# A change to a kernel

A Trainium2 kernel in raw Bass. Each change is traced through the code before it is run; then its result is given, and at the end why.

## The inputs

The reference program's inputs, by name, type and shape:

~~~text
x: float32 [3125, 768]
src: int32 [53125]
dst: int32 [53125]
L0_gnn_W1: float32 [768, 2048]
L0_gnn_att_src1: float32 [4, 512]
L0_gnn_att_dst1: float32 [4, 512]
L0_gnn_b1: float32 [2048]
L0_gnn_W2: float32 [2048, 768]
L0_gnn_att_src2: float32 [1, 768]
L0_gnn_att_dst2: float32 [1, 768]
L0_gnn_b2: float32 [768]
L0_mix_w_qkv: float32 [2304, 768]
L0_mix_w_proj: float32 [768, 768]
L0_mix_b_proj: float32 [768]
L0_mix_proj_mat: float32 [256, 64]
L0_ffn_Wr: float32 [768, 8]
L0_ffn_br: float32 [8]
L0_ffn_W1: float32 [8, 768, 192]
L0_ffn_b1: float32 [8, 192]
L0_ffn_W2: float32 [8, 192, 768]
L0_ffn_b2: float32 [8, 768]
L0_ffn_ln_g: float32 [768]
L0_ffn_ln_b: float32 [768]
~~~

## The kernel

This version passes the check below. Parts that the changes do not touch are left out, as marked.

~~~python
from contextlib import ExitStack, nullcontext
import concourse.bass as bass
from concourse import mybir
F32 = mybir.dt.float32
F32R = mybir.dt.float32r
I32 = mybir.dt.int32
ALU = mybir.AluOpType
ACT = mybir.ActivationFunctionType
AX = mybir.AxisListType
P = 128
N = 3125
NT = (N + P - 1) // P
NP = NT * P
LAST = N - (NT - 1) * P
D = 768
KC = D // P
HEADS = 12
DH = D // HEADS
M = 256
VW = DH + 1
MIX_EPS = 1e-4
LN_EPS = 1e-5
GH = 4
# ... lines 24 to 26 left out
TW = 32
# ... lines 28 to 31 left out
SLOTS = 5
CAP = SLOTS * P
BIG = 1.0e30
NEXP = 8
BLOCK = 16
SG = 16
SH = SG // 2
QUAD = GH * SH
# ... lines 40 to 46 left out
CTXW = HEADS * 2 * VW
MIXW = CTXW + NT * HEADS
# ... lines 49 to 74 left out
class Pool:
# ... lines 76 to 94 left out
    def sb(self, name, shape, dt=F32):
        return self.stack.enter_context(self.nc.sbuf_tensor(f"{self.tag}_{name}", shape, dt))
    def sb2(self, name, shape, dt=F32):
        return [self.sb(f"{name}{b}", shape, dt) for b in range(2)]
    def bank(self, name):
        return self.stack.enter_context(self.nc.psum_tensor(f"{self.tag}_{name}", [P, 512], F32))
    def sem(self, name):
        s = self.stack.enter_context(self.nc.semaphore(f"{self.tag}_{name}"))
        self.sems.append(s.num)
        Pool.live.add(s.num)
        return s
    def sem2(self, name):
        return [self.sem(f"{name}{b}") for b in range(2)]
# ... lines 108 to 115 left out
        mm = pe.matmul(out, x_lo[k], w_hi[k], start=False, stop=(last and k == n - 1))
# ... lines 117 to 123 left out
        mm = pe.matmul(out, x_lo[k], w_hi[k], start=False, stop=(k == n - 1))
# ... lines 125 to 146 left out
class EdgeRanges:
    NB = EP // BLOCK
    ROWS = 120
    PARTS = 4
    KEYS = 5
    def __init__(self, nc, io, dram, keep, t):
        self.io, self.dram, self.keep = io, dram, keep
# ... lines 154 to 161 left out
        self.at, self.blk = t.sb("at", [P, KEYS], I32), t.sb("blk", [P, KEYS, BLOCK], I32)
# ... lines 163 to 258 left out
def phase_q(nc, io, dram, keep):
# ... lines 260 to 263 left out
    GT = P // SG
    DST = slice(AL1 + GH, TROW1)
    HALF = ((0, 384), (384, 384))
    with Pool(nc, "q") as s:
# ... lines 268 to 455 left out
        def _(dve):
# ... lines 457 to 505 left out
            def diag(t):
# ... lines 507 to 511 left out
                dve.tensor_scalar(keep["diag"][:, t * HEADS:(t + 1) * HEADS].rearrange("p (g e i) -> p g e i", e=2, i=2),
                                  dsum[:, :].rearrange("p (g i e) -> p g e i", i=2, e=2),
                                  -0.5 * DH ** -0.5, None, ALU.mult).then_inc(diag_done, 1)
# ... lines 515 to 622 left out
def mix_keys(nc, io, dram, keep, merged):
    WK = 2 * D
    RING = 21
    SETS = NP // TW
    SLOT = 6
    FIRST = 2 * P - SG
    GT = P // SG
    ZW = 6 * QUAD
# ... lines 631 to 635 left out
    with Pool(nc, tag) as s:
# ... lines 637 to 640 left out
        acc, ones = s.sb("acc", [P, CTXW]), s.sb("ones", [P, P])
# ... lines 642 to 646 left out
        gemm, dash, cx = [s.bank(f"gemm{i}") for i in range(2)], [s.bank(f"dash{i}") for i in range(2)], s.bank("cx")
        xt_in, c_in, mix_out = s.sem2("xt_in"), s.sem("c_in"), s.sem("mix_out")
        (ones_set, acc_set, vsum_set, run_set, gemm_full, kc_done, vc_done, kt_full, kth_done, ktl_done, sq_done, dsum_done, kd_done,
         dash_full, mx_done, nr_done, exp_done, rmax_done, dgm_done, top_full, top_done, run_done, neg_done, rd_done, sc_done,
         alpha_done, vs_done, vsum_done, cx_full, acc_done, eps_full, eps_done) = (s.sem(n) for n in (
             "ones_set", "acc_set", "vsum_set", "run_set", "gemm_full", "kc_done", "vc_done", "kt_full", "kth_done", "ktl_done",
             "sq_done", "dsum_done", "kd_done", "dash_full", "mx_done", "nr_done", "exp_done", "rmax_done", "dgm_done",
             "top_full", "top_done", "run_done", "neg_done", "rd_done", "sc_done", "alpha_done", "vs_done", "vsum_done",
# ... lines 655 to 675 stand in the diff
            stage = [rows[:, 2 * SLOT + b, 0:384] for b in range(SR)]
        else:
            stage = [s.sb(f"stage{b}", [P, 384])[:, :] for b in range(SR)]
        staged, whi_done, wlo_done = [s.sem(f"staged{b}") for b in range(SR)], s.sem("whi_done"), s.sem("wlo_done")
        JOBS = [(k, 384 * c) for c in range(4) for k in range(KC)]
        blk = s.block()
        PARTS = ((0, 0, 0, P), (1, 1, 0, P), (2, 0, 0, P // 2), (2, 1, P // 2, P // 2))
        def place(u, i):
            return (SLOT * u + i) % RING
# ... lines 685 to 690 stand in the diff
        @blk.sync
        def _(sp):
            with sp.If(mine(sp)):
                def load_weights(n, m):
                    for n in range(n, m):
                        k, o = JOBS[n]
                        if n >= SR:
                            sp.wait_ge(wlo_done, n - SR + 1)
                        sp.dma_start(stage[n % SR], io["wqkvT"][k * P:(k + 1) * P, D + o:D + o + 384]).then_inc(staged[n % SR], 16)
# ... lines 700 to 702 left out
                    for buf, n in ((xt_h, "xt_h"), (xt_l, "xt_l")):
                        sp.dma_start(buf[t % 2][:, :, :].rearrange("p k n -> p (k n)").bitcast(F32), dram[n][t, :, :]).then_inc(xt_in[t % 2], 16)
# ... lines 705 to 711 stand in the diff
                                     io["near"][:, bass.ds(lo, 2 * FIRST)].rearrange("s (c p) -> c s p", c=2)[:, :, 0:P]).then_inc(e_in[b], 16)
                        sp.dma_start(e[b][3 * g + 2:3 * g + 3, :, :].rearrange("a s (c p) -> a s c p", c=2)[:, :, :, SH:P // 2],
                                     io["near"][:, bass.ds(lo + P, P - SG)].rearrange("(a s) (c p) -> a s c p", a=1, c=2)).then_inc(e_in[b], 16)
                    if part < 2:
                        sp.dma_start(e[b][2:24:3, part, :].rearrange("g (c p) -> g c p", c=2)[:, :, 0:SH],
# ... lines 717 to 726 stand in the diff
                        for c in range(2):
# ... lines 728 to 743 stand in the diff
                    for c, half, a, n in PARTS:
                        sp.dma_start(mid[a:a + n, c, :], io["group_mid"][half * SH:half * SH + SH].partition_broadcast(n)).then_inc(c_in, 16)
                for t in range(NT + 2):
                    for quarter in range(4):
# ... lines 748 to 750 left out
                            load_ald(t)
# ... lines 752 to 764 stand in the diff
                for i, n in enumerate(("pj_h", "pj_l")):
# ... lines 766 to 768 left out
        def _(pool):
            with pool.If(mine(pool)):
                pool.memset(ones[:, :], 1.0).then_inc(ones_set, 1)
                pool.memset(vsum[:, :], 0.0).then_inc(vsum_set, 1)
                if merged:
                    bound = pool.alloc_register("k_bound")
                    pool.reg_mov(bound, NP - 1)
                def gathers(u):
                    t, i = u // 4, u % 4
                    if u == 2:
                        pool.wait_ge(wlo_done, 4 * KC)
                    pool.wait_ge(pick_done, t + 1)
                    pool.sem_inc(gather_go, 1)
                    freed = 0
                    for n in range(SLOT):
                        over = SLOT * u + n - RING
                        if over >= 0 and over // SLOT + 1 > freed:
                            freed = over // SLOT + 1
                            pool.wait_ge(num_full, freed)
# ... lines 788 to 802 left out
                for t in range(NT + 1):
                    for quarter in range(4):
# ... lines 805 to 807 left out
                        if merged and 0 <= u < SETS:
                            gathers(u)
        @blk.scalar
        def _(act):
# ... lines 812 to 821 stand in the diff
                        act.wait_ge(dsum_done, t)
                        act.wait_ge(kt_full, 2 * t)
                    act.activation(k_row[:, 384 * c:384 * c + 384], gemm[c][:, 0:384], ACT.Copy).then_inc(kc_done, 1)
                def v_copy(t, c):
# ... lines 826 to 829 left out
                    act.activation(vh, gemm[c][:, 0:384].rearrange("p (h d) -> p h d", d=DH), ACT.Copy).then_inc(vc_done, 1)
# ... lines 831 to 850 left out
                def scales(t):
# ... lines 852 to 856 left out
                    if t >= 2:
                        act.wait_ge(acc_done, 4 * (t - 2) + 4)
# ... lines 859 to 870 stand in the diff
                        k, o = JOBS[n]
                        act.wait_ge(staged[n % SR], 16 * (n // SR + 1))
                        act.activation(w_hi[:, k, o:o + 384], stage[n % SR], ACT.Copy).then_inc(whi_done, 1)
                weights_high(0)
                for t in range(NT + 2):
                    for quarter in range(4):
                        u = set_of(t, quarter)
                        if u is not None and u >= 1:
                            result(u - 1)
                        if u is not None:
                            weights(u)
                        if t == 0 and quarter < 3:
# ... lines 883 to 892 stand in the diff
                            scales(t - 1)
# ... lines 894 to 902 left out
        def _(dve):
            with dve.If(mine(dve)):
# ... lines 905 to 937 left out
                    dve.tensor_scalar(dgm[:, :], keep["ident"][:, :], rmax[:, 0:1], None, ALU.mult).then_inc(dgm_done, 1)
# ... lines 939 to 972 left out
                def diag(t):
# ... lines 974 to 981 left out
                def indices(t):
                    b = t % 2
                    if t == 0:
                        dve.wait_ge(c_in, 96)
                    dve.wait_ge(ids_full, t + 1)
                    if t >= 2:
                        dve.wait_ge(other_done, 3 * (t - 1))
                    src = cx[:, 0:24].rearrange("p (s g c) -> p s c g", s=4, g=2)
                    dst = cx[:, 24:48].rearrange("p (s g c) -> p s c g", s=4, g=2)
                    dve.tensor_scalar(rel[b][:, :].rearrange("p (s c g) -> p s c g", s=4, c=3), dst, -float(t * P), None,
                                      ALU.add).then_inc(rel_done, 1)
                    dve.wait_ge(rel_done, t + 1)
                    dve.tensor_tensor(rel[b][:, :], rel[b][:, :], offs[:, :], ALU.subtract).then_inc(cen_done, 1)
                    dve.wait_ge(cen_done, t + 1)
                    if t:
                        dve.wait_ge(pick_done, t)
                    dve.tensor_tensor(far[:, :], rel[b][:, :], rel[b][:, :], ALU.mult).then_inc(sqr_done, 1)
                    dve.wait_ge(sqr_done, t + 1)
                    dve.tensor_scalar(far[:, :], far[:, :], 0.25 * SG * SG, float(FAR) if t else 0.0, ALU.is_gt, ALU.mult).then_inc(far_done, 1)
                    dve.wait_ge(far_done, t + 1)
                    dve.tensor_tensor(pick[t % 3][:, :].rearrange("p (s c g) -> p s c g", s=4, c=3), src,
                                      far[:, :].rearrange("p (s c g) -> p s c g", s=4, c=3), ALU.add).then_inc(pick_done, 1)
# ... lines 1004 to 1016 left out
                def logits(u):
                    t, i = u // 4, u % 4
                    dve.wait_ge(rows_in[i], 16 * SLOT * (u // 4 + 1))
                    dve.wait_ge(pen_done, t + 1)
                    if u >= 2:
                        dve.wait_ge(num_full, u - 1)
                    z = wt[u % 2][:, :]
                    head = min(SLOT, RING - place(u, 0))
                    for a, n in ((0, head), (head, SLOT - head)):
                        if n:
                            p0 = place(u, a)
                            ins = dve.tensor_tensor(
                                z[:, QUAD * a:QUAD * (a + n)].rearrange("p (n h d) -> p n h d", h=GH, d=SH),
                                rows[:, p0:p0 + n, AL1:AL1 + GH].unsqueeze(3).to_broadcast([P, n, GH, SH]),
# ... lines 1031 to 1047 stand in the diff
                    dve.tensor_scalar(dg[:, :], keep["ident"][:, :], mcol[:, 0:1], None, ALU.mult).then_inc(dg_done, 1)
# ... lines 1049 to 1055 stand in the diff
                        dve.wait_ge(rden_done, u)
                    for i in range(2):
                        dve.tensor_scalar(den[:, i:i + 1], num[i][:, 384:385], 1e-16, None, ALU.add).then_inc(den_done, 1)
                    dve.wait_ge(den_done, 2 * u + 2)
# ... lines 1060 to 1065 stand in the diff
                    dve.wait_ge(whi_done, n + 1)
                    dve.tensor_tensor(w_lo[:, k, o:o + 384], stage[n % SR], w_hi[:, k, o:o + 384].bitcast(F32),
                                      ALU.subtract).then_inc(wlo_done, 1)
                if merged:
                    indices(0)
                    penalty(0)
                for t in range(NT + 2):
                    for quarter in range(4):
                        u, nx = set_of(t, quarter), next_set(t, quarter)
# ... lines 1075 to 1082 left out
                        if nx is not None:
                            logits(nx)
                        if quarter == 3 and 1 <= t <= NT:
# ... lines 1086 to 1099 stand in the diff
                        if quarter == 3:
                            if 1 <= t <= NT:
                                scale_values(t - 1)
                            if t < NT:
                                diag(t)
                if merged:
                    denominator(SETS - 1)
                av = acc[:, :].rearrange("p (h a d) -> p h a d", a=2, d=VW)
                dve.wait_ge(eps_full, 2)
                dve.wait_ge(acc_done, 4 * NT)
# ... lines 1110 to 1117 left out
        def _(pe):
            with pe.If(mine(pe)):
# ... lines 1120 to 1146 left out
                def contexts(t, i):
                    if i == 0:
                        pe.wait_ge(vs_done, 2 * t + 2)
# ... lines 1150 to 1155 stand in the diff
                                       v[t % 2][:, h * VW:(h + 1) * VW], start=True, stop=True)
                    mm.then_inc(cx_full, 1)
                def spread_max(t):
                    pe.wait_ge(dgm_done, t + 1)
# ... lines 1160 to 1194 stand in the diff
                        pe.wait_ge(out_done, 2 * u)
                    w = wt[u % 2]
                    for half in range(2):
# ... lines 1198 to 1209 left out
                    mm.then_inc(num_full, 1)
                pe.wait_ge(ones_set, 1)
                for t in range(NT + 2):
                    for quarter in range(4):
                        u, w = set_of(t, quarter), next_set(t, quarter)
                        if u is not None:
                            edge_spread(u)
                        if t >= 2 and quarter < 2:
                            contexts(t - 2, 2 * quarter)
                        if t < NT:
# ... lines 1220 to 1237 stand in the diff
                pe.wait_ge(vsum_done, NT)
                for i in range(2):
                    pe.matmul(dash[i][:, 0:384], ones[:, :], vsum[:, 384 * i:384 * i + 384], start=True, stop=True).then_inc(eps_full, 1)
def setup(nc, io, keep, s):
    keep["ident"] = s.sb("ident", [P, P])
    keep["ranges"], keep["longest"] = s.sb("ranges", [1, 2 * P], I32), s.sb("longest", [1, 2], I32)
    keep["rows_in"] = [[s.stack.enter_context(nc.semaphore(f"rows_in{n}_{b}")) for b in range(4)] for n in range(2)]
    keep["rows_in_general"] = [s.stack.enter_context(nc.semaphore(f"rows_in_general{n}")) for n in range(2)]
# ... lines 1246 to 1263 left out
    keep["diag"], keep["lo16"] = s.sb("diag", [P, NT * HEADS]), s.sb("lo16", [1, 2 * P], I32)
# ... lines 1265 to 1281 left out
def phase_f(nc, io, dram, keep):
    with Pool(nc, "f") as s:
        w_hi, w_lo = s.sb("w_hi", [P, KC, HID], F32R), s.sb("w_lo", [P, KC, HID], F32R)
        ident = keep["ident"]
# ... lines 1286 to 1296 left out
        SR = 12
# ... lines 1298 to 1437 left out
        SR = 16
# ... lines 1439 to 1552 left out
def aggregate_general(nc, io, dram, keep, layer):
    H = GH if layer == 1 else 1
    HD = H * TW
    TROW = TROW1 if layer == 1 else TROW2
# ... lines 1557 to 1561 left out
    with Pool(nc, f"x{layer}") as s:
        ids, pick, ones = s.sb("ids", [P, NP]), s.sb("pick", [P, 2 * GH]), s.sb("ones", [P, P])
        e, rows = s.sb("e", [P, 2, SLOTS], I32), s.sb("rows", [P, SLOTS, TROW])
        ald, own = s.sb("ald", [P, HD]), s.sb("own", [HD, TROW])
        mask, pen = s.sb("mask", [P, SLOTS, TW]), s.sb("pen", [P, SLOTS, TW])
        z, zmax, wt = s.sb("z", [P, SLOTS, HD]), s.sb("zmax", [P, HD]), s.sb("wt", [P, SLOTS, HD])
        mcol, zs, mrun, m2, shrink, scale, den, rden = (s.sb(n, [HD, 1]) for n in (
            "mcol", "zs", "mrun", "m2", "shrink", "scale", "den", "rden"))
        junk, dg = s.sb("junk", [HD, 2 * GH]), s.sb("dg", [HD, HD])
        acc, outb = s.sb("acc", [HD, D + 1]), s.sb("outb", [HD, D])
        res, bias = s.sb("res", [TW, D]), s.sb("bias", [TW, D])
        zt, mrow = s.bank("zt"), s.bank("mrow")
        num = [s.bank(f"num{i}") for i in range(2)]
        rows_in = keep["rows_in_general"][layer - 1]
# ... lines 1576 to 1685 left out
                    chain(dve.tensor_scalar(dg[:, :], keep["ident"][0:HD, 0:HD], m2[:, 0:1], None, ALU.mult))
# ... lines 1687 to 1718 left out
        def _(pe):
            with pe.If(too_long(pe)):
                pe.wait_ge(ones_set, 1)
                def group(at, n, T):
# ... lines 1723 to 1727 left out
                    for c in range(SLOTS):
                        for i, (a, o, w) in enumerate(HALF):
                            mm = pe.matmul(num[i][0:HD, 0:w], wt[:, c, :], rows[:, c, o:o + w], start=(c == 0),
                                           stop=(c == SLOTS - 1))
                            if c == SLOTS - 1:
                                mm.then_inc(num_full, 1)
                groups(pe, lambda T: None, group, lambda T, n: None)
def mix_out(nc, io, dram, keep, merged):
    GR = P // TW
    S = GR * SLOTS
    RING = 32
    XR = 5
    HALF = ((0, 384), (384, D + 1 - 384))
    SUMMED = ((0, 1), (2,), (3,), (4,), (), ())
# ... lines 1742 to 1748 stand in the diff
        mx, nb, rdn = s.sb("mx", [P, 2]), s.sb2("nb", [P, HEADS]), s.sb("rdn", [P, HEADS])
        att, at = s.sb2("att", [P, D]), s.sb("at", [P, KC, P])
        x = [s.sb(f"x{i}", [P, D]) for i in range(XR)]
# ... lines 1752 to 1758 stand in the diff
         att_done, atr_full, at_done, proj_full, res_done) = (s.sem(n) for n in (
             "eps_set", "bias_done", "xb_done", "dash_full", "mx_done", "nb_done", "exp_done", "turn_full", "qpa_done",
             "qpd_done", "num_full", "rdn_done", "att_done", "atr_full", "at_done", "proj_full", "res_done"))
        if merged:
            ramp, ones = s.sb("ramp", [P, P]), s.sb("ones", [P, P])
            e = [s.sb(f"e{b}", [P, 2, S], I32) for b in range(4)]
            rows = s.sb("rows", [P, RING, TROW2])
            ald, own = s.sb2("ald", [P, P]), s.sb2("own", [P, TROW2])
            rel = s.sb("rel", [P, SLOTS, GR])
            other, z = s.sb("other", [P, SLOTS, GR, TW]), s.sb("z", [P, SLOTS, GR, TW])
            wt = s.sb2("wt", [P, SLOTS, GR, TW])
            zmax, dg = s.sb("zmax", [P, P]), s.sb("dg", [P, P])
            mcol, zs, zself, m2, dself, den, rden = (s.sb(n, [P, 1]) for n in ("mcol", "zs", "zself", "m2", "dself", "den", "rden"))
            wself = s.sb2("wself", [P, 1])
            acc = s.sb("acc", [P, D + 1])
            zbank = s.bank("zbank")
            out_b = [s.bank(f"out{i}") for i in range(2)]
            ramp_in, e_in = s.sem("ramp_in"), [s.sem(f"e_in{b}") for b in range(4)]
            ald_in, own_in, rows_in = s.sem2("ald_in"), s.sem2("own_in"), keep["rows_in"][1]
            (ones_set, gather_go, rel_done, other_done, z1_done, z2_done, z3_done, zmax_done, zt_full, mcol_done, zs_done,
             zself_done, m2_done, dg_done, dself_done, mrow_full, shift_done, wself_done, wt_done, slot_done, acc_done,
             den_done, rden_done, out_done) = (s.sem(n) for n in (
                 "ones_set", "gather_go", "rel_done", "other_done", "z1_done", "z2_done", "z3_done", "zmax_done", "zt_full",
# ... lines 1782 to 1788 stand in the diff
        def place(h, c):
            return (S * h + GR * c) % RING
        @blk.sync
        def _(sp):
            with sp.If(mine(sp)):
                def load_q(t):
                    if t >= 2:
                        sp.wait_ge(dash_full, 6 * (t - 1))
                    for buf, src in ((qt_h, "qt_h"), (qt_l, "qt_l")):
                        sp.dma_start(buf[t % 2][:, :, :].rearrange("p k n -> p (k n)").bitcast(F32),
                                     dram[src][t, :, :]).then_inc(q_in[t % 2], 16)
# ... lines 1800 to 1803 left out
                def load_edges(h):
                    if h >= 4:
                        sp.wait_ge(z1_done, h - 3)
                    for k in range(GR):
                        lo = sp.value_load(keep["ranges"][0:1, 2 * (GR * h + k):2 * (GR * h + k) + 1], min_val=0, max_val=EP)
                        sp.dma_start(e[h % 4][:, :, k * SLOTS:(k + 1) * SLOTS],
                                     io["edges"][:, bass.ds(lo, CAP)].rearrange("s (p c) -> p s c", c=SLOTS)).then_inc(e_in[h % 4], 16)
                def load_own(h):
                    if h >= 2:
                        sp.wait_ge(acc_done, 2 * (h - 1))
                    sp.dma_start(ald[h % 2][:, :], dram["ald2"][h * P:(h + 1) * P, :].rearrange("d h -> (d h)").partition_broadcast(P)).then_inc(ald_in[h % 2], 16)
                    sp.dma_start(own[h % 2][:, :], tab[h * P:(h + 1) * P, :]).then_inc(own_in[h % 2], 16)
                def store(t):
                    if merged:
                        sp.wait_ge(out_done, t + 1)
# ... lines 1819 to 1840 stand in the diff
                    if t + 2 < NT:
                        load_q(t + 2)
# ... lines 1843 to 1848 stand in the diff
                    sp.wait_ge(stored[i], 16 * ((NT - i + XR - 1) // XR))
        @blk.gpsimd
        def _(pool):
            with pool.If(mine(pool)):
                pool.memset(eps[:, :], MIX_EPS).then_inc(eps_set, 1)
                if merged:
                    pool.memset(ones[:, :], 1.0).then_inc(ones_set, 1)
                def gathers(h):
                    pool.wait_ge(e_in[h % 4], 16 * GR * (h // 4 + 1))
# ... lines 1858 to 1919 left out
                        edge_exps(t)
# ... lines 1921 to 1927 stand in the diff
                    dve.wait_ge(dash_full, 6 * t + g + 1)
                    if t or g:
                        dve.wait_ge(nb_done, 6 * t + g)
                    dve.tensor_reduce(mx[:, :], dash[g % 2][:, :].rearrange("p (e m) -> p e m", m=M), AX.X,
# ... lines 1932 to 1936 left out
                    dve.scalar_tensor_tensor(out=nb[t % 2][:, 2 * g:2 * g + 2], in0=mx[:, :], scalar=-1.0,
                                             in1=diag[:, o:o + 2], op0=ALU.mult, op1=ALU.add).then_inc(nb_done, 1)
# ... lines 1939 to 2018 left out
                    dve.tensor_scalar(dg[:, :], keep["ident"][:, :], m2[:, 0:1], None, ALU.mult).then_inc(dg_done, 1)
# ... lines 2020 to 2073 left out
        def _(pe):
            with pe.If(mine(pe)):
# ... lines 2076 to 2081 left out
                def turns(t, g):
# ... lines 2083 to 2087 left out
                    for i in range(4):
                        mm = pe.transpose(turn[:, i * P:(i + 1) * P], qp[:, 2 * g * M + i * P:2 * g * M + (i + 1) * P], keep["ident"][:, :])
# ... lines 2090 to 2096 stand in the diff
                    for a, h in enumerate(group_heads(g)):
                        for m in range(2):
                            c = (h % 4) * VW
                            mm = pe.matmul(num[:, c:c + VW], qpt[g % 2][:, (2 * a + m) * P:(2 * a + m + 1) * P],
                                           ctx[:, (2 * h + m) * VW:(2 * h + m + 1) * VW], start=(m == 0), stop=(m == 1),
                                           skip_group_check=True)
                    mm.then_inc(num_full, 1)
                def att_turns(t, i):
# ... lines 2105 to 2110 left out
                    for j in range(3):
                        k = 3 * i + j
                        mm = pe.transpose(pj[:, j * P:(j + 1) * P], att[t % 2][:, k * P:(k + 1) * P], keep["ident"][:, :])
# ... lines 2114 to 2120 stand in the diff
                        pe.wait_ge(res_done, 2 * t + 1)
                    for k in range(KC):
                        mm = pe.matmul(pj[:, 0:384], at[:, k, :], w[:, k, 384 * c:384 * c + 384], start=(k == 0), stop=(k == KC - 1))
                    mm.then_inc(proj_full, 1)
                def edge_turn(h):
                    pe.wait_ge(zmax_done, h + 1)
                    if h:
                        pe.wait_ge(shift_done, h)
                    pe.transpose(zbank[:, 0:P], zmax[:, :], keep["ident"][:, :]).then_inc(zt_full, 1)
# ... lines 2130 to 2169 left out
def phase_route(nc, io, dram, keep, moe):
    XR, S, PAD, LP, WT = 3, 3, 16, 4, 64
    JOBS = [(e, c) for e in range(NEXP) for c in range(2)]
    w2_h, w2_l = moe["w2_h"], moe["w2_l"]
    with Pool(nc, "r") as s:
# ... lines 2175 to 2180 left out
        br, ramp, ids = s.sb("br", [P, NEXP]), s.sb("ramp", [P, NEXP]), s.sb("ids", [P, NT])
        iota, tri, ones = s.sb("iota", [P, P]), s.sb("tri", [P, P]), s.sb("ones", [P, P])
        lg, rest, eq = (s.sb(n, [P, NT, NEXP]) for n in ("lg", "rest", "eq"))
        hot, marked, at = s.sb("hot", [P, 2, NT, NEXP]), s.sb("marked", [P, NT, NEXP]), s.sb("at", [P, NT, NEXP])
# ... lines 2185 to 2193 left out
        count_b, part = logit_b, (part_b, list_b)
# ... lines 2195 to 2404 left out
        def _(pe):
            ident = keep["ident"]
# ... lines 2407 to 2455 left out
def phase_experts(nc, io, dram, keep, moe):
    R, YR, SR = 4, 3, 3
    w1, w2_h, w2_l, b1 = moe["w1"], moe["w2_h"], moe["w2_l"], moe["b1"]
    with Pool(nc, "e") as s:
# ... lines 2460 to 2579 left out
        def _(pe):
            ident = keep["ident"]
# ... lines 2582 to 2636 left out
def phase_combine(nc, io, dram, keep, moe, out):
    R = 4
    with Pool(nc, "o") as s:
# ... lines 2640 to 2644 left out
        c_in, x_in, stored = s.sem("c_in"), [s.sem(f"x_in{b}") for b in range(R)], [s.sem(f"stored{b}") for b in range(R)]
# ... lines 2646 to 2724 left out
    dram = {
        "tab1": scratch("tab1", (NP, TROW1)), "ald_sets": scratch("ald_sets", (2, NP // SG, QUAD)),
        "res": scratch("res", (NP, D)), "agg1": scratch("agg1", (NP * GH, D)), "h1": scratch("h1", (NP, HID)),
        "tab2": scratch("tab2", (NP, TROW2)), "ald2": scratch("ald2", (NP, 1)), "x2": scratch("x2", (NP, D)),
    }
# ... lines 2730 to 2735 left out
        dram[n] = scratch(n, (NT, P, D))
    dram["mix"], dram["pj"] = scratch("mix", (P, MIXW)), scratch("pj", (2, P, M))
    keep = {}
# ... lines 2739 to 2763 left out
    io = {n: nc.dram_tensor(f"in_{n}", a.shape, mybir.dt.from_np(a.dtype), kind="ExternalInput").ap()
          for n, a in arrays.items()}
# ... lines 2766 to 2806 left out
~~~

## The check

Each version is built for the chip and then run in the instruction-level simulator with its race detector on. The run must end, and the outputs must be finite and agree with the reference within bounds. A version can fail by a data race, a semaphore race, a deadlock, NaN or inf, wrong values, a read of memory that it has not written, or a refusal by the build. The simulator fills memory that was never written with NaN and refuses most reads of bytes that still belong to an earlier tile.

## Change 1, to the kernel above

~~~diff
--- before.py
+++ after.py
@@ -655,21 +655,21 @@
              "cx_full", "acc_done", "eps_full", "eps_done"))
         if merged:
             rows = s.sb("rows", [P, RING, TROW1])
-            e, ef = s.sb2("e", [24, 2, P], I32), s.sb("ef", [24, 2, P])
+            e = s.sb2("e", [24, 2, P], I32)
             offs, mid = s.sb("offs", [P, 24]), s.sb("mid", [P, 3, SH])
             rel, far = s.sb2("rel", [P, 24]), s.sb("far", [P, 24])
             pick = [s.sb(f"pick{b}", [P, 24], I32) for b in range(3)]
-            pen, ald = s.sb("pen", [P, 24, SH]), s.sb2("ald", [P, 3, GT, QUAD])
-            wt = s.sb2("wt", [P, ZW])
+            pen, ald = s.sb("pen", [P, 24, SH]), s.sb2("ald", [P, 2, GT, QUAD])
+            wt, zmax, aside = s.sb2("wt", [P, ZW]), s.sb("zmax", [P, P]), s.sb("aside", [P, 2])
             mcol, dg, den, rden = s.sb("mcol", [P, 1]), s.sb("dg", [P, P]), s.sb("den", [P, 2]), s.sb("rden", [P, 2])
-            outb = s.sb("outb", [P, D])
+            outb = s.sb2("outb", [P, D])
             zbank, num = s.bank("zbank"), [s.bank(f"num{i}") for i in range(2)]
-            e_in, ald_in, stored, rows_in = s.sem2("e_in"), s.sem2("ald_in"), s.sem("stored"), keep["rows_in"][0]
+            e_in, ald_in, stored, rows_in = s.sem2("e_in"), s.sem2("ald_in"), s.sem2("stored"), keep["rows_in"][0]
             (gather_go, ef_done, ids_full, rel_done, cen_done, sqr_done, far_done, pick_done, other_done, pen_done, z1_done,
-             z2_done, z3_done, zt_full, mcol_done, dg_done, mrow_full, shift_done, wt_done, num_full, den_done,
+             z2_done, z3_done, zmax_done, aside_set, zt_full, mcol_done, dg_done, mrow_full, shift_done, wt_done, num_full, den_done,
              rden_done, out_done) = (s.sem(n) for n in (
                  "gather_go", "ef_done", "ids_full", "rel_done", "cen_done", "sqr_done", "far_done", "pick_done", "other_done",
-                 "pen_done", "z1_done", "z2_done", "z3_done", "zt_full", "mcol_done", "dg_done", "mrow_full",
+                 "pen_done", "z1_done", "z2_done", "z3_done", "zmax_done", "aside_set", "zt_full", "mcol_done", "dg_done", "mrow_full",
                  "shift_done", "wt_done", "num_full", "den_done", "rden_done", "out_done"))
         SR = 9
         if merged:
@@ -685,6 +685,13 @@
         def set_of(t, quarter):
             u = 4 * (t - 1) + quarter
             return u if merged and 0 <= u < SETS else None
+        def listed(t, quarter):
+            first = {(0, 1): 0, (1, 1): 1, (2, 0): 2}
+            if not merged:
+                return None
+            if t < 2 or quarter < 2:
+                return first.get((t, quarter))
+            return t + 1 if quarter == 2 and t + 1 < NT else None
         def next_set(t, quarter):
             u = 4 * (t - 1) + quarter + 1
             return u if merged and 0 <= u < SETS else None
@@ -705,7 +712,7 @@
                 def load_edges(t, part):
                     b = t % 2
                     if t >= 2 and part == 0:
-                        sp.wait_ge(ef_done, t - 1)
+                        sp.wait_ge(ids_full, t - 1)
                     for g in (2 * part, 2 * part + 1):
                         lo = sp.value_load(keep["lo16"][0:1, 8 * t + g:8 * t + g + 1], min_val=0, max_val=EP)
                         sp.dma_start(e[b][3 * g:3 * g + 2, :, :],
@@ -717,10 +724,10 @@
                                      io["node_ints"][t * P:(t + 1) * P].rearrange("(g c d) -> g c d", c=2, d=SH)).then_inc(e_in[b], 16)
                 def load_ald(t):
                     if t >= 2:
-                        sp.wait_ge(z2_done, 4 * (t - 1))
-                    for c, half, a, n in PARTS:
-                        sp.dma_start(ald[t % 2][a:a + n, c, :, :].rearrange("p g n -> p (g n)"),
-                                     dram["ald_sets"][half, t * GT:(t + 1) * GT, :].rearrange("g n -> (g n)").partition_broadcast(n)).then_inc(ald_in[t % 2], 16)
+                        sp.wait_ge(z2_done, 12 * (t - 1))
+                    for half in range(2):
+                        sp.dma_start(ald[t % 2][:, half, :, :].rearrange("p g n -> p (g n)"),
+                                     dram["ald_sets"][half, t * GT:(t + 1) * GT, :].rearrange("g n -> (g n)").partition_broadcast(P)).then_inc(ald_in[t % 2], 16)
                 def store(u):
                     sp.wait_ge(out_done, 2 * u + 2)
                     for g in range(2):
@@ -728,16 +735,16 @@
                             j = 2 * g + c
                             sp.dma_start(dram["agg1"][u * P + 2 * QUAD * g:u * P + 2 * QUAD * g + 2 * QUAD, 384 * c:384 * c + 384]
                                          .rearrange("(a n) f -> n a f", a=2),
-                                         outb[QUAD * j:QUAD * j + QUAD, :].rearrange("n (a f) -> n a f", a=2)).then_inc(stored, 16)
+                                         outb[u % 2][QUAD * j:QUAD * j + QUAD, :].rearrange("n (a f) -> n a f", a=2)).then_inc(stored[u % 2], 16)
                 load_xt(0)
-                load_weights(0, SR)
                 if merged:
+                    load_weights(0, KC)
                     for part in range(4):
                         load_edges(0, part)
-                        load_weights(SR + 3 * part, SR + 3 * part + 3)
-                    load_weights(SR + 12, 4 * KC)
+                        load_weights(KC + 2 * part, KC + 2 * part + 2)
+                    load_weights(KC + 8, 4 * KC)
                 else:
-                    load_weights(SR, 4 * KC)
+                    load_weights(0, 4 * KC)
                 sp.dma_start(pad[:, :], io["pad_rows"]).then_inc(c_in, 16)
                 if merged:
                     sp.dma_start(offs[:, :], io["group_offsets"].partition_broadcast(P)).then_inc(c_in, 16)
@@ -752,13 +759,15 @@
                         u = set_of(t, quarter)
                         if u is not None and u >= 1:
                             store(u - 1)
-                        if merged and t == 0:
-                            load_edges(1, quarter)
+                        if merged and t == 0 and quarter == 0:
+                            for part in range(4):
+                                load_edges(1, part)
                         if merged and t + 2 < NT:
                             load_edges(t + 2, quarter)
                 if merged:
                     store(SETS - 1)
-                    sp.wait_ge(stored, 64 * SETS)
+                    for b in range(2):
+                        sp.wait_ge(stored[b], 64 * ((SETS - b + 1) // 2))
                 sp.wait_ge(eps_done, 6)
                 sp.dma_start(dram["mix"][:, 0:CTXW], acc[:, :]).then_inc(mix_out, 16)
                 sp.dma_start(dram["mix"][:, CTXW:MIXW], keep["diag"][:, :]).then_inc(mix_out, 16)
@@ -812,10 +821,10 @@
             with act.If(mine(act)):
                 def result(u):
                     act.wait_ge(rden_done, u + 1)
-                    if u:
-                        act.wait_ge(stored, 64 * u)
+                    if u >= 2:
+                        act.wait_ge(stored[u % 2], 64 * (u // 2))
                     for i in range(2):
-                        act.activation(outb[:, 384 * i:384 * i + 384], num[i][:, 0:384], ACT.Copy, scale=rden[:, i:i + 1]).then_inc(out_done, 1)
+                        act.activation(outb[u % 2][:, 384 * i:384 * i + 384], num[i][:, 0:384], ACT.Copy, scale=rden[:, i:i + 1]).then_inc(out_done, 1)
                 def k_copy(t, c):
                     act.wait_ge(gemm_full, 4 * t + c + 1)
                     if t and c == 0:
@@ -859,12 +868,10 @@
                     act.activation(alpha[t % 2][:, :], run[(t + 1) % 2][:, :], ACT.Exp, bias=neg[:, 0:1]).then_inc(alpha_done, 1)
                 def numbers(t):
                     act.wait_ge(e_in[t % 2], 18 * 16 * (t // 2 + 1))
-                    if t:
-                        act.wait_ge(ids_full, t)
-                    act.activation(ef[:, :, :].rearrange("g s p -> g (s p)"), e[t % 2][:, :, :].rearrange("g s p -> g (s p)"),
-                                   ACT.Copy).then_inc(ef_done, 1)
+                    ids = e[t % 2][:, :, :].rearrange("g s p -> g (s p)")
+                    act.activation(ids.bitcast(F32), ids, ACT.Copy).then_inc(ef_done, 1)
                 def weights(u):
-                    act.wait_ge(shift_done, u + 1)
+                    act.wait_ge(shift_done, 3 * u + 3)
                     act.activation(wt[u % 2][:, :], wt[u % 2][:, :], ACT.Exp).then_inc(wt_done, 1)
                 def weights_high(c):
                     for n in range(KC * c, KC * c + KC):
@@ -883,10 +890,8 @@
                             weights_high(quarter + 1)
                         if t < NT and quarter < 2:
                             k_copy(t, quarter)
-                        if merged and t == 0 and quarter == 1:
-                            numbers(0)
-                        if merged and quarter == 2 and t + 1 < NT:
-                            numbers(t + 1)
+                        if listed(t, quarter) is not None:
+                            numbers(listed(t, quarter))
                         if t < NT and quarter >= 2:
                             v_copy(t, quarter - 2)
                         if quarter == 3 and 1 <= t <= NT:
@@ -1031,17 +1036,29 @@
                                 pen[:, SLOT * i + a:SLOT * i + a + n, :].unsqueeze(2).to_broadcast([P, n, GH, SH]), ALU.add)
                     ins.then_inc(z1_done, 1)
                     dve.wait_ge(z1_done, u + 1)
-                    dve.wait_ge(ald_in[t % 2], 64 * (t // 2 + 1))
-                    zc = z.rearrange("p (c n) -> p c n", c=3)
-                    dve.tensor_tensor(zc, zc, ald[t % 2][:, :, 2 * i:2 * i + 2, :].rearrange("p c g n -> p c (g n)"),
-                                      ALU.add).then_inc(z2_done, 1)
-                    dve.wait_ge(z2_done, u + 1)
+                    dve.wait_ge(ald_in[t % 2], 32 * (t // 2 + 1))
+                    av = ald[t % 2][:, :, 2 * i:2 * i + 2, :].rearrange("p c g n -> p c (g n)")
+                    zc = z[:, 0:P].rearrange("p (c n) -> p c n", c=2)
+                    dve.tensor_tensor(zc, zc, av, ALU.add).then_inc(z2_done, 1)
+                    for half in range(2):
+                        o = slice(64 * half, 64 * half + 64)
+                        dve.tensor_tensor(z[o, P:ZW], z[o, P:ZW], av[o, half, :], ALU.add).then_inc(z2_done, 1)
+                    dve.wait_ge(z2_done, 3 * u + 3)
                     dve.scalar_tensor_tensor(out=z, in0=z, scalar=SLOPE, in1=z, op0=ALU.mult, op1=ALU.max).then_inc(z3_done, 1)
+                    dve.wait_ge(z3_done, u + 1)
+                    if u:
+                        dve.wait_ge(zt_full, u)
+                    else:
+                        dve.wait_ge(aside_set, 4)
+                    for half in range(2):
+                        o = slice(64 * half, 64 * half + 64)
+                        dve.scalar_tensor_tensor(out=zmax[:, o], in0=z[:, P:ZW], scalar=aside[:, half:half + 1], in1=z[:, o],
+                                                 op0=ALU.add, op1=ALU.max).then_inc(zmax_done, 1)
                 def column_max(u):
                     dve.wait_ge(zt_full, u + 1)
                     if u:
                         dve.wait_ge(dg_done, u)
-                    dve.tensor_reduce(mcol[:, :], zbank[:, 0:ZW], AX.X, ALU.max).then_inc(mcol_done, 1)
+                    dve.tensor_reduce(mcol[:, :], zbank[:, 0:P], AX.X, ALU.max).then_inc(mcol_done, 1)
                     dve.wait_ge(mcol_done, u + 1)
                     if u:
                         dve.wait_ge(mrow_full, u)
@@ -1049,7 +1066,10 @@
                 def shift(u):
                     dve.wait_ge(mrow_full, u + 1)
                     z = wt[u % 2][:, :]
-                    dve.tensor_tensor(z, z, zbank[:, ZW:2 * ZW], ALU.subtract).then_inc(shift_done, 1)
+                    dve.tensor_tensor(z[:, 0:P], z[:, 0:P], zbank[:, P:2 * P], ALU.subtract).then_inc(shift_done, 1)
+                    for half in range(2):
+                        o = slice(64 * half, 64 * half + 64)
+                        dve.tensor_tensor(z[o, P:ZW], z[o, P:ZW], zbank[o, P + 64 * half:P + 64 * half + 64], ALU.subtract).then_inc(shift_done, 1)
                 def denominator(u):
                     dve.wait_ge(num_full, u + 1)
                     if u:
@@ -1060,6 +1080,10 @@
                     if u:
                         dve.wait_ge(out_done, 2 * u)
                     dve.reciprocal(rden[:, :], den[:, :]).then_inc(rden_done, 1)
+                if merged:
+                    for half in range(2):
+                        for a in range(2):
+                            dve.memset(aside[64 * a:64 * a + 64, half:half + 1], 0.0 if a == half else -BIG).then_inc(aside_set, 1)
                 dve.memset(acc[:, :], 0.0).then_inc(acc_set, 1)
                 dve.memset(run[1][:, :], -BIG).then_inc(run_set, 1)
                 for n, (k, o) in enumerate(JOBS):
@@ -1086,14 +1110,16 @@
                             running_max(t - 1)
                         if t >= 2 and quarter < 2:
                             rescale(t - 2, 2 * quarter + 1)
-                        if merged and quarter == 2 and t + 1 < NT:
-                            indices(t + 1)
+                        if t and listed(t, quarter) is not None:
+                            indices(listed(t, quarter))
                         if quarter < 3 and 1 <= t <= NT:
                             maxima(t - 1, 2 * quarter)
+                        if nx is not None and quarter == 3 and t:
+                            column_max(nx)
                         if quarter == 3 and t < NT:
                             k_low(t, 0)
                             k_low(t, 1)
-                        if nx is not None:
+                        if nx is not None and not (quarter == 3 and t):
                             column_max(nx)
                         if quarter == 2 and 1 <= t <= NT:
                             row_max(t - 1)
@@ -1150,6 +1176,8 @@
                         pe.wait_ge(exp_done, 12 * t + 12)
                     elif t or i:
                         pe.wait_ge(acc_done, 4 * t + i)
+                    if merged and t == 0 and i == 2:
+                        pe.wait_ge(pick_done, 3)
                     for j in range(6):
                         h, m = 3 * i + j // 2, j % 2
                         mm = pe.matmul(cx[:, j * VW:(j + 1) * VW], kp[:, h * M + m * P:h * M + (m + 1) * P],
@@ -1160,35 +1188,29 @@
                     if t:
                         pe.wait_ge(acc_done, 4 * t)
                     if merged:
-                        pe.wait_ge(pick_done, min(t + 3, NT))
+                        pe.wait_ge(pick_done, min(t + 3, NT) if t else 2)
                     pe.matmul(cx[:, 0:P], ones[:, :], dgm[:, :], start=True, stop=True).then_inc(top_full, 1)
                 def index_turns(t):
                     pe.wait_ge(ef_done, t + 1)
                     if t:
                         pe.wait_ge(pick_done, t)
+                    if t == 2:
+                        pe.wait_ge(top_done, 1)
+                        pe.wait_ge(acc_done, 2)
                     if t >= 3:
                         pe.wait_ge(top_done, t - 2)
                         pe.wait_ge(acc_done, 4 * (t - 3) + 4)
                     for i in range(2):
-                        mm = pe.transpose(cx[:, 24 * i:24 * i + 24], ef[:, i, :], keep["ident"][0:24, 0:24])
+                        mm = pe.transpose(cx[:, 24 * i:24 * i + 24], e[t % 2][:, i, :].bitcast(F32), keep["ident"][0:24, 0:24])
                     mm.then_inc(ids_full, 1)
                 def edge_turn(u):
-                    pe.wait_ge(z3_done, u + 1)
+                    pe.wait_ge(zmax_done, 2 * u + 2)
                     if u:
-                        pe.wait_ge(shift_done, u)
-                    z = wt[u % 2]
-                    pe.transpose(zbank[:, 0:P], z[:, 0:P], keep["ident"][:, :])
-                    for a in range(2):
-                        o = slice(64 * a, 64 * a + 64)
-                        mm = pe.matmul(zbank[o, P:ZW], z[o, P:ZW], keep["ident"][o, o], start=True, stop=True)
-                    mm.then_inc(zt_full, 1)
+                        pe.wait_ge(shift_done, 3 * u)
+                    pe.transpose(zbank[:, 0:P], zmax[:, :], keep["ident"][:, :]).then_inc(zt_full, 1)
                 def edge_spread(u):
                     pe.wait_ge(dg_done, u + 1)
-                    pe.matmul(zbank[:, ZW:ZW + P], ones[:, :], dg[:, :], start=True, stop=True)
-                    for a in range(2):
-                        o = slice(64 * a, 64 * a + 64)
-                        mm = pe.matmul(zbank[o, ZW + P:2 * ZW], ones[o, 0:64], dg[o, o], start=True, stop=True)
-                    mm.then_inc(mrow_full, 1)
+                    pe.matmul(zbank[:, P:2 * P], ones[:, :], dg[:, :], start=True, stop=True).then_inc(mrow_full, 1)
                 def edge_sums(u):
                     pe.wait_ge(wt_done, u + 1)
                     if u:
@@ -1220,18 +1242,18 @@
                             product(t, quarter)
                         if t >= 2 and quarter < 2:
                             contexts(t - 2, 2 * quarter + 1)
-                        if merged and t == 0 and quarter == 1:
-                            index_turns(0)
-                        if merged and quarter == 2 and t + 1 < NT:
-                            index_turns(t + 1)
+                        if listed(t, quarter) is not None:
+                            index_turns(listed(t, quarter))
                         if quarter < 3 and 1 <= t <= NT:
                             dashes(t - 1, 2 * quarter)
                         if quarter == 3 and 1 <= t <= NT:
                             spread_max(t - 1)
+                        if w is not None and quarter == 3 and t:
+                            edge_turn(w)
                         if quarter == 3 and t < NT:
                             k_turns(t, 0)
                             k_turns(t, 1)
-                        if w is not None:
+                        if w is not None and not (quarter == 3 and t):
                             edge_turn(w)
                         if u is not None:
                             edge_sums(u)
@@ -1742,7 +1764,7 @@
     tab = dram["tab2"]
     with Pool(nc, "m" if merged else "c") as s:
         pj_h, pj_l = s.sb("pj_h", [P, M], F32R), s.sb("pj_l", [P, M], F32R)
-        mix = s.sb("mix", [P, MIXW])
+        ctx, diag = s.sb("ctx", [P, CTXW]), s.sb("diag", [P, NT * HEADS])
         w = s.sb("w", [P, KC, D])
         qt_h, qt_l = s.sb2("qt_h", [P, KC, P], F32R), s.sb2("qt_l", [P, KC, P], F32R)
         qp, qpt = s.sb("qp", [P, HEADS * M]), s.sb2("qpt", [P, 4 * P])
@@ -1752,7 +1774,7 @@
         bias, eps = s.sb("bias", [P, D]), s.sb("eps", [P, 1])
         dash, turn = [s.bank(f"dash{i}") for i in range(2)], s.bank("turn")
         num, pj = s.bank("num"), s.bank("pj")
-        mix_in, bias_in, q_in = s.sem("mix_in"), s.sem("bias_in"), s.sem2("q_in")
+        ctx_in, diag_in, bias_in, q_in = s.sem("ctx_in"), s.sem("diag_in"), s.sem("bias_in"), s.sem2("q_in")
         pj_in, w_in = s.sem("pj_in"), s.sem("w_in")
         x_in, stored = [s.sem(f"x_in{i}") for i in range(XR)], [s.sem(f"stored{i}") for i in range(XR)]
         (eps_set, bias_done, xb_done, dash_full, mx_done, nb_done, exp_done, turn_full, qpa_done, qpd_done, num_full, rdn_done,
@@ -1782,7 +1804,6 @@
                  "mcol_done", "zs_done", "zself_done", "m2_done", "dg_done", "dself_done", "mrow_full", "shift_done",
                  "wself_done", "wt_done", "slot_done", "acc_done", "den_done", "rden_done", "out_done"))
         blk = s.block()
-        ctx, diag = mix[:, 0:CTXW], mix[:, CTXW:MIXW]
         def mine(eng):
             longest = eng.value_load(keep["longest"][0:1, 0:1], min_val=0, max_val=2 * EP)
             return longest <= CAP if merged else longest > CAP
@@ -1819,22 +1840,22 @@
                     else:
                         sp.wait_ge(res_done, 2 * t + 2)
                     sp.dma_start(dram["x2" if merged else "res"][t * P:(t + 1) * P, :], x[t % XR][:, :]).then_inc(stored[t % XR], 16)
-                if merged:
-                    load_edges(0)
                 load_q(0)
                 for i, (buf, n) in enumerate(((pj_h, 0), (pj_l, 1))):
                     sp.dma_start(buf[:, :].bitcast(F32), dram["pj"][n, :, :]).then_inc(pj_in, 16)
-                sp.dma_start(mix[:, :], dram["mix"]).then_inc(mix_in, 16)
+                sp.dma_start(diag[:, :], dram["mix"][:, CTXW:MIXW]).then_inc(diag_in, 16)
+                if merged:
+                    sp.dma_start(ramp[:, :], io["node_ids"][0:P].partition_broadcast(P)).then_inc(ramp_in, 16)
+                    load_edges(0)
+                sp.dma_start(ctx[:, :], dram["mix"][:, 0:CTXW]).then_inc(ctx_in, 16)
                 sp.dma_start(bias[:, :], io["bproj"].partition_broadcast(P)).then_inc(bias_in, 16)
                 if merged:
                     sp.dma_start(att[1][:, :], io["b2"].partition_broadcast(P)).then_inc(bias_in, 16)
-                    sp.dma_start(ramp[:, :], io["node_ids"][0:P].partition_broadcast(P)).then_inc(ramp_in, 16)
                 load_x(0)
                 load_q(1)
                 load_x(1)
                 if merged:
                     load_edges(1)
-                sp.dma_start(w[:, :, :], io["wprojT"].rearrange("(k p) n -> p k n", p=P)).then_inc(w_in, 16)
                 for t in range(NT + 2):
                     if merged and t + 2 < NT:
                         load_edges(t + 2)
@@ -1843,6 +1864,9 @@
                         load_x(t + 2)
                     if merged and t < NT:
                         load_own(t)
+                    if t == 0:
+                        for k in range(KC):
+                            sp.dma_start(w[:, k, :], io["wprojT"][k * P:(k + 1) * P, :]).then_inc(w_in, 16)
                     if t >= 2:
                         store(t - 2)
                 for i in range(XR):
@@ -1921,7 +1945,7 @@
         @blk.vector
         def _(dve):
             with dve.If(mine(dve)):
-                dve.wait_ge(mix_in, 16)
+                dve.wait_ge(diag_in, 16)
                 if merged:
                     dve.wait_ge(ramp_in, 16)
                 def maxima(t, g):
@@ -2090,7 +2114,7 @@
                     mm.then_inc(turn_full, 1)
                 def heads_out(t, g):
                     if t == 0 and g == 0:
-                        pe.wait_ge(mix_in, 16)
+                        pe.wait_ge(ctx_in, 16)
                     pe.wait_ge((qpa_done, qpd_done)[g % 2], 3 * t + g // 2 + 1)
                     if g % 2 == 0 and (t or g):
                         pe.wait_ge(att_done, 3 * t + g // 2)
@@ -2114,7 +2138,7 @@
                     mm.then_inc(atr_full, 1)
                 def project(t, c):
                     if t == 0 and c == 0:
-                        pe.wait_ge(w_in, 16)
+                        pe.wait_ge(w_in, 16 * KC)
                     if c == 0:
                         pe.wait_ge(at_done, 2 * t + 2)
                     else:
~~~

### Trace

1. Hunks in order.
   - mix_keys allocations: `ef` goes, `ald` shrinks to 2 halves, `zmax`, `aside` and a second `outb` come, `stored` becomes a pair, and `zmax_done` and `aside_set` are new.
   - `listed` sets the index schedule.
   - `load_edges` waits on `ids_full`; `load_ald` issues 2 DMAs and waits on `12 * (t - 1)`.
   - `store`, `result` and the final wait use `stored[u % 2]`. The weight and edge prologue is reordered, and `load_edges(1, *)` is bunched at (0,0).
   - `numbers` converts `e` in place, and `weights` waits for `3u + 3`.
   - `logits`, `column_max` and `shift` work through `zmax`; `aside` gets four memsets. DVE and PE move the quarter-3 edge maximum ahead of the k work.
   - `contexts`, `spread_max`, `index_turns` and `edge_turn` change their waits on banks `cx` and `zbank`, and `edge_spread` its matmuls.
   - mix_out: `mix` is split into `ctx` and `diag`, DMAs are reordered, and `w` arrives in six DMAs.

2. Space. Bytes per partition: `ef` -1024, `ald` -2 * 1024, `zmax` +512, `aside` +8, `outb` +3072. Growth is 520 bytes. The total cannot be formed because allocations are left out. The three added semaphores are few beside the 256 on the core, of which some are reserved. In mix_out, `ctx` plus `diag` equals the old `mix`.

3. Does every index list get one turn on each engine? `listed` gives (0,1)->0, (1,1)->1, (2,0)->2, then (t,2)->t+1 for t = 2..23, so lists 3..24. ACT, PE and DVE use the same function, except list 0 on DVE, which runs before the loop; `if t and listed(...)` excludes it inside. For `merged` false it returns None throughout. Complete.

4. Is the in-place conversion overwritten early? `act.activation(ids.bitcast(F32), ids, ACT.Copy)` reads and writes the same 4-byte words of `e[t % 2]`, element for element. PE waits `ef_done, t + 1` before the transpose. The reload for t waits `ids_full, t - 1`, which the transpose of list t-2 raises. For t=2 that is 1, for t=24 it is 23. `e_in[0]` cannot receive list 2's increments until list 0 passed its 288 wait. The closing line is `sp.wait_ge(ids_full, t - 1)`.

5. Can sync's new wait close a cycle? At (0,0) `load_edges(2, 0)` needs `ids_full` 1, from PE at (0,1); list 0 was loaded in the prologue. At (1,0) `load_edges(3, 0)` needs 2, from PE (1,1), which needs `numbers(1)` on ACT after `result(0)`, `weights(1)` and `k_copy(1, 1)`. `result(0)` has no stored wait, and list 1 was loaded at sync (0,0). At (2,0) list 4 needs 3, raised by PE (2,0), whose list 2 data was loaded during t=0. Lines 748 to 750 and part of the load loop are left out, but `load_ald(t)` serves `logits(4t)` at (t,3), late enough. No printed cycle appears.

6. Weight prologue: 0..5, pairs to 13, then 14..23. With SR=9, job 9 needs `wlo_done` 1, and job 14 needs 6, all from `weights_high(0)`. Job 15 needs 7, from ACT (0,0); job 23 needs 15, from ACT (0,1). `numbers(0)` comes after `weights_high(2)`, which needs only jobs through 17. DVE finishes the low parts before `indices(0)`, with `weights_high(3)` at (0,2) not blocked by it. No cycle.

7. Bank `cx`. List 1 at PE (1,1) waits `pick_done` 1; no context is in the bank yet. `spread_max(0)` at (1,3) waits `pick_done` 2, covering lists 0 and 1. At (2,0) come contexts 0 and 1, then list 2, which waits `top_done` 1 and `acc_done` 2; DVE has `rescale(0, 1)` ahead of `indices(2)`, so this resolves. Context i=2 at (2,1) waits `pick_done` 3, the last read of list 2. List 3 at (2,2) waits `acc_done` 4; `spread_max(1)` waits 4 picks. For t=12, `spread_max(12)` waits 15, lists 0..14; the last visit waits 25. Could PE overwrite a bank still being read? Each reuse has its wait.

8. Other readers of the moved schedule. Gathers of sets 4..7 need pick 2, made at (1,1); `logits(4)` is at (1,3). Sets 8..11 need pick 3 at (2,0), for `logits(8)` at (2,3). `rel[0]` is rewritten by `indices(2)` after `other_done` 3. Where `penalty(1)` stands is left out, but it must follow `logits(3)` at (1,2) since `pen` is single, and that is after `indices(1)`.

9. Arithmetic of `logits`. QUAD=32, ZW=192. `av` is [128,2,64], the first add covers columns 0..127, and the tail takes half 0 on partitions 0..63 and half 1 on 64..127. These are the old `PARTS`. `z2_done` rises 3 per set, matching `3 * u + 3` and, over four sets, `12 * (t - 1)`. Two `ald` DMAs give 32 per load.

10. `zmax`: for half h, `aside` is 0 on the partitions whose tail belongs to h and -1e30 elsewhere, so the maximum takes exactly the right tail values. The add operand is [128,64] against `z[:, o]` [128,64]. `aside_set` 4 covers four memsets. Reuse of `zmax` waits `zt_full, u`; that transpose preceded `shift(u - 1)`. The transpose and 128-wide reduce give one maximum per destination column, and the spread puts it at `zbank[:, P:2 * P]`; `shift` reads columns P + 64*half for each tail. Values agree with the old form up to rounding-free maxima. Operand pairs start in one quadrant, so the hang the Trainium skill describes for differing SBUF quadrants does not arise.

11. Bank `zbank`: the spread follows `dg_done`, hence the reduce's end; the next transpose waits `shift_done, 3 * u`. The PSUM collision that the Trainium skill warns of, two engines in one bank and quadrant, is kept out. ACT's exponential waits all three subtractions.

12. Quarter-3 reorder at (1,3). PE: `spread_max(0)`, `edge_turn(4)`, `k_turns`. DVE: `logits(4)`, `running_max(0)`, `column_max(4)`, `k_low`. `edge_turn(4)` needs `zmax_done` 10 and `shift_done` 12, both ahead on DVE; `running_max` gets its bank first. No inversion. At (0,3) both engines retain k first.

13. `outb`: `result(2)` waits `stored[0]` 64, set by `store(0)` at sync (1,1). `result(99)` waits `stored[1]` 49 * 64 = 3136. The end waits 50 * 64 on each. Increments of different stores on one semaphore are separated by the `out_done` chain.

14. mix_out. DVE waits `diag_in` and `ramp_in`, both issued early; PE waits `ctx_in` before `heads_out`. `w` needs 96 = 16 * KC, a full count. It is issued after `load_q(2)`, which needs `dash_full` 6, tile 0 only, independent of `w`. Other uses of `mix` may stand in left-out lines; none is printed.

15. No fault is found. The riskiest new access is list 2's transpose into `cx` amid the contexts, closed by `pe.wait_ge(acc_done, 2)` before it and `pe.wait_ge(pick_done, 3)` after it. The forecast is that the check passes, with residual doubt over left-out waits.

Verdict before the run: it passes the check (chance of passing: 84 in 100).

### Result

The version passed the check. It also gave the right result on a Trainium2 chip.

## Why change 1 passed

A near version failed with a data race:

~~~text
RaceCondition: Serialization hazard (Pool instruction with Q7 core 4 writing SBUF partitions 64-79 then Pool instruction with Q7 core 0 writing SBUF partitions 64-79): the earlier instruction is Pool instruction #93 and engine Pool is only synchronized with Pool instructions through #91 when the current instruction issues; two Q7 cores both reading, or both writing, the same 16 SBUF partitions at the same time can corrupt data and hang the Pool engine (seen on trn2 hardware). Make the Pool engine wait for the earlier instruction's completion before it issues the current one.
Earlier instruction:
[cut]
~~~

From that version to this one:

~~~diff
--- before.py
+++ after.py
@@ -781,7 +781,4 @@
                 pool.memset(vsum[:, :], 0.0).then_inc(vsum_set, 1)
                 if merged:
-                    for half in range(2):
-                        for a in range(2):
-                            pool.memset(aside[64 * a:64 * a + 64, half:half + 1], 0.0 if a == half else -BIG).then_inc(aside_set, 1)
                     bound = pool.alloc_register("k_bound")
                     pool.reg_mov(bound, NP - 1)
@@ -1084,4 +1081,8 @@
                         dve.wait_ge(out_done, 2 * u)
                     dve.reciprocal(rden[:, :], den[:, :]).then_inc(rden_done, 1)
+                if merged:
+                    for half in range(2):
+                        for a in range(2):
+                            dve.memset(aside[64 * a:64 * a + 64, half:half + 1], 0.0 if a == half else -BIG).then_inc(aside_set, 1)
                 dve.memset(acc[:, :], 0.0).then_inc(acc_set, 1)
                 dve.memset(run[1][:, :], -BIG).then_inc(run_set, 1)
~~~

The most fragile new data is `aside`, whose four column pieces start at partitions 0 and 64. In this version they are written by `dve.memset(aside[64 * a:64 * a + 64, half:half + 1], ...)`, and `dve.wait_ge(aside_set, 4)` holds the first reader of `aside` until all four are complete.

The near version issued the same memsets on Pool, straight after `pool.memset(vsum[:, :], 0.0)`, with no Pool wait. The message states the rule that decides the case: two Q7 cores must not both write the same 16 partitions at the same time. Cores are counted from the operand's start. A full-width memset from partition 0 gives 64-79 to core 4, while a memset starting at 64 gives them to core 0. The earlier instruction, #93, is likely the `vsum` memset and the later one likely the first `aside` memset with `a` equal to 1; the printed part of the message names neither. The different buffers do not help, because the rule concerns partitions. The Trainium skill adds that consecutive Pool instructions are no barrier between cores.

`aside_set` guarded only the DVE reader, never the next Pool instruction. Moving the memsets to DVE removes the start-64 Pool operands; the two remaining printed Pool memsets in `mix_keys`, `ones` and `vsum`, both start at 0, so each core keeps its partitions. The message calls the hazard real on trn2; the near version on a chip is not run.

The trace in hindsight. The forecast was right. Step 10 decided the part nearest to the known fault: four `aside` memsets against `aside_set` 4, then the reuse wait `zt_full, u`. It did not say that their engine matters, which is the point the near version shows. Steps 7, 11 and 13 closed the bank and `outb` reuse with waits that recount correctly. Step 8 inferred the place of `penalty(1)`, step 12 placed `shift(3)` ahead of `edge_turn(4)`, and steps 5 and 14 rested partly on left-out lines. The pass settles those doubts for the simulator, and the separate chip run gave the right result.

To carry over. When small memsets starting at a partition other than 0 are added on Pool, check whether a neighbouring unwaited Pool instruction with a different start gives the same 16 partitions to another Q7 core, even in another buffer; a semaphore awaited only by the reader on another engine does not order the two.
